# First version of a batched graph-attention block with residual and layer norm: five hand-synchronised engine programs, software-pipelined across batches

A Trainium2 kernel in raw Bass, reviewed for correctness before it was run.

## The reference

~~~python
import numpy as np
import jax
import jax.numpy as jnp
def _softmax(x, axis=-1):
    return jax.nn.softmax(x, axis=axis)
def _gelu(x):
    return jax.nn.gelu(x, approximate=True)
def _silu(x):
    return jax.nn.silu(x)
def _sigmoid(x):
    return jax.nn.sigmoid(x)
def _layernorm(x, axis=-1, eps=1e-05):
    m = jnp.mean(x, axis=axis, keepdims=True)
    v = jnp.var(x, axis=axis, keepdims=True)
    return (x - m) / jnp.sqrt(v + eps)
def _scatter_add(tgt, idx, src, axis=0):
    return tgt.at[idx].add(src)
def _segment_sum(src, seg, n):
    return jax.ops.segment_sum(src, seg, n)
kernel_name = 'mk_adj_resnorm_d1_adj_r2_34e60a'
def setup_inputs(seed: int=0):
    np.random.seed(seed)
    _w = jnp.asarray
    def _rec_inputs():
        import jax
        import jax.numpy as jnp
        _gk = jax.random.key(seed)
        x = -0.0002928 + 1 * jax.random.normal(jax.random.fold_in(_gk, 1), (16, 512, 256), jnp.float32)
        _a = jax.random.bernoulli(jax.random.fold_in(_gk, 2), 0.00390625, (16, 512, 512))
        _a = jnp.logical_or(_a, jnp.swapaxes(_a, -1, -2))
        _a = jnp.logical_or(_a, jnp.eye(512, dtype=bool))
        adj = _a.astype(jnp.int32)
        return (x, adj)
    x, adj = _rec_inputs()
    def _L0_gnn_setup():
        import jax, jax.numpy as jnp
        import numpy as np
        B, N, D = (8, 512, 256)
        NH = 8
        DK = D // NH
        key = jax.random.key(seed)
        ks = jax.random.split(key, 6)
        x = jax.random.normal(ks[0], (B, N, D), dtype=jnp.float32)
        adj = jax.random.randint(ks[1], (B, N, N), 0, 2, dtype=jnp.int32)
        adj = jnp.maximum(adj, jnp.eye(N, dtype=jnp.int32)[None])
        s = 1.0 / np.sqrt(D)
        Wq = jax.random.normal(ks[2], (D, D), dtype=jnp.float32) * s
        Wk = jax.random.normal(ks[3], (D, D), dtype=jnp.float32) * s
        Wv = jax.random.normal(ks[4], (D, D), dtype=jnp.float32) * s
        Wo = jax.random.normal(ks[5], (D, D), dtype=jnp.float32) * s
        return {'x': x, 'adj': adj, 'Wq': Wq, 'Wk': Wk, 'Wv': Wv, 'Wo': Wo}
    _L0_gnn_all = _L0_gnn_setup()
    _L0_gnn_in = {k: v for k, v in _L0_gnn_all.items() if k in ('Wq', 'Wk', 'Wv', 'Wo')}
    del _L0_gnn_all
    return {'x': x, 'adj': adj, 'L0_gnn_Wq': _L0_gnn_in['Wq'], 'L0_gnn_Wk': _L0_gnn_in['Wk'], 'L0_gnn_Wv': _L0_gnn_in['Wv'], 'L0_gnn_Wo': _L0_gnn_in['Wo']}
def reference(x, adj, L0_gnn_Wq, L0_gnn_Wk, L0_gnn_Wv, L0_gnn_Wo):
    import jax
    import jax.numpy as jnp
    def _L0_gnn_ref(x, adj, Wq, Wk, Wv, Wo):
        import jax, jax.numpy as jnp
        import numpy as np
        B, N, D = (8, 512, 256)
        NH = 8
        DK = D // NH
        b, n, d = x.shape
        sqrt_dk = jnp.asarray(np.sqrt(DK), dtype=x.dtype)
        def heads(t):
            return t.reshape(b, n, NH, DK).transpose(0, 2, 1, 3)
        q = heads(x @ Wq)
        k = heads(x @ Wk)
        v = heads(x @ Wv)
        scores = jnp.einsum('bhnd,bhmd->bhnm', q, k) / sqrt_dk
        mask = adj.astype(bool)[:, None]
        scores = jnp.where(mask, scores, -jnp.inf)
        attn = jax.nn.softmax(scores, axis=-1)
        out = jnp.einsum('bhnm,bhmd->bhnd', attn, v)
        out = out.transpose(0, 2, 1, 3).reshape(b, n, d)
        return jax.nn.relu(out) @ Wo
    x = _layernorm(x + _L0_gnn_ref(x, adj, L0_gnn_Wq, L0_gnn_Wk, L0_gnn_Wv, L0_gnn_Wo), axis=-1)
    return x
_drawn_inputs = setup_inputs
def setup_inputs(seed=0):
    import zlib
    import numpy as np
    out = dict(_drawn_inputs(seed))
    spreads = {}
    factors = {}
    for name, (base, spread) in spreads.items():
        noise = np.random.default_rng([zlib.crc32(name.encode()), seed]).standard_normal(out[name].shape)
        drawn = base * np.exp(spread * noise) if base else spread * noise
        out[name] = jnp.asarray(drawn.astype(out[name].dtype))
    for name, factor in factors.items():
        out[name] = (out[name] * factor).astype(out[name].dtype)
    return out
~~~

## The kernel

A first version; none has passed the check yet.

The kernel computes masked eight-head attention, the ReLU output projection, the residual and the layer norm for 16 batches, with every engine running its own program and counting semaphores ordering them. Scores come from a three-term float32r high/low split stacked to a contraction of 96. The mask is added and the row minimum taken in one vector instruction, and Exp yields the denominators. Projections, transposes and the previous batch's output work are slotted between the 32 score steps of the current batch, so that two PSUM work banks serve all of them and TensorE stays busy.

~~~python
from contextlib import ExitStack
import numpy as np
import concourse.bass as bass
from concourse import mybir
F32 = mybir.dt.float32
F32R = mybir.dt.float32r
BF16 = mybir.dt.bfloat16
I32 = mybir.dt.int32
ALU = mybir.AluOpType
ACT = mybir.ActivationFunctionType
P = 128
NEG_EDGE = 1.0e30
EPS = 1e-5
def build(nc, x, adj, wq, wk, wv, wo, out):
    B, N, D = x.shape
    NH, DK = 8, D // 8
    NT = N // P
    DT = D // P
    HG = P // DK
    NG = NH // HG
    GS = NT * HG
    STEPS = NG * GS
    AHEAD = 3
    SCALE = -1.0 / float(np.sqrt(DK))
    assert (NT, DT, HG, NG) == (4, 2, 4, 2)
    x_d = x.rearrange("b (t p) d -> b p t d", p=P)
    adj_d = adj.rearrange("b (t p) m -> b p t m", p=P)
    out_d = out.rearrange("b (t p) d -> b p t d", p=P)
    with ExitStack() as ctx:
        def sb(name, shape, dt=F32):
            return ctx.enter_context(nc.sbuf_tensor(name, shape, dt))
        def sem(name):
            return ctx.enter_context(nc.semaphore(name))
        def psum(name, shape):
            return ctx.enter_context(nc.psum_tensor(name, shape, F32))
        ident = sb("ident", [P, P])
        w_in = sb("w_in", [P, 3, DT, D])
        w_hi = sb("w_hi", [P, 3, DT, D], F32R)
        w_lo = sb("w_lo", [P, 3, DT, D], F32R)
        wo_sb = sb("wo_sb", [P, DT, D])
        x_in = sb("x_in", [P, NT, D])
        x_res = sb("x_res", [P, NT, D])
        adj_in = sb("adj_in", [P, NT, N], I32)
        mask = sb("mask", [P, NT, N], BF16)
        xt_hi = sb("xt_hi", [P, DT, N], F32R)
        xt_lo = sb("xt_lo", [P, DT, N], F32R)
        qk_hi = sb("qk_hi", [P, 2, N], F32R)
        qk_lo = sb("qk_lo", [P, 2, N], F32R)
        q_stack = sb("q_stack", [3 * DK, NH, N], F32R)
        k_stack = sb("k_stack", [3 * DK, NH, N], F32R)
        v_sb = sb("v_sb", [P, NT, D])
        masked_sc = sb("masked_sc", [P, 4, N])
        row_min = sb("row_min", [P, STEPS])
        probs = sb("probs", [P, 4, N])
        den = sb("den", [P, NG, GS])
        rden = sb("rden", [P, NG, GS])
        rden_x = sb("rden_x", [P, NG, GS, DK])
        rden_t = sb("rden_t", [P, N])
        probs_t = [sb(f"probs_t{g}", [P, HG, NT, N]) for g in range(NG)]
        relu_t = [sb(f"relu_t{g}", [P, N]) for g in range(NG)]
        z = sb("z", [P, NT, D])
        stats = sb("stats", [P, NT, 6])
        mean_var = sb("mean_var", [P, NT, 2])
        var_eps = sb("var_eps", [P, NT])
        rstd = sb("rstd", [P, NT])
        minus_half = sb("minus_half", [P, NT])
        out_sb = sb("out_sb", [P, NT, D])
        sc_ps = psum("sc_ps", [P, 2, N])
        tr_ps = psum("tr_ps", [P, 2, N])
        av_ps = psum("av_ps", [P, NG, N])
        work_ps = psum("work_ps", [P, 2, N])
        s_const = sem("s_const")
        s_w = sem("s_w")
        s_whi = sem("s_whi")
        s_wlo = sem("s_wlo")
        s_x = sem("s_x")
        s_xres = sem("s_xres")
        s_adj = sem("s_adj")
        s_mask = sem("s_mask")
        s_stack = [sem(f"s_stack{g}") for g in range(NG)]
        s_scored = sem("s_scored")
        s_masked = sem("s_masked")
        s_exped = sem("s_exped")
        s_turned = sem("s_turned")
        s_copied_a = sem("s_copied_a")
        s_copied_v = sem("s_copied_v")
        s_av = sem("s_av")
        s_recip = sem("s_recip")
        s_rdx = sem("s_rdx")
        s_rd = sem("s_rd")
        s_rdc = sem("s_rdc")
        s_relu = sem("s_relu")
        s_xt = sem("s_xt")
        s_xhi = sem("s_xhi")
        s_xlo = sem("s_xlo")
        s_qk = sem("s_qk")
        s_qkhi = sem("s_qkhi")
        s_qklo = sem("s_qklo")
        s_v = sem("s_v")
        s_vc = sem("s_vc")
        s_y = sem("s_y")
        s_z = sem("s_z")
        s_stats = sem("s_stats")
        s_aggr = sem("s_aggr")
        s_ve = sem("s_ve")
        s_rstd = sem("s_rstd")
        s_norm = sem("s_norm")
        s_out = sem("s_out")
        block = ctx.enter_context(nc.Block())
        def over_batches(eng, batch):
            batch(0, True, False)
            with eng.Fori(1, B - 1) as b:
                batch(b, False, False)
            batch(B - 1, False, True)
        def start_met(eng):
            eng.wait_ge(s_adj, 16)
        @block.sync
        def _(sp):
            def load_x(b):
                sp.dma_start(x_in[:], x_d[b]).then_inc(s_x, 16)
            def load_adj(b):
                sp.dma_start(adj_in[:], adj_d[b]).then_inc(s_adj, 16)
            def stack(g):
                for dst, which in ((q_stack, 0), (k_stack, 1)):
                    order = (qk_hi, qk_hi, qk_lo) if which == 0 else (qk_hi, qk_lo, qk_hi)
                    for r, part in enumerate(order):
                        for h in range(HG):
                            sp.dma_start(dst[r * DK:(r + 1) * DK, HG * g + h, :].bitcast(F32),
                                         part[h * DK:(h + 1) * DK, which, :].bitcast(F32)).then_inc(s_stack[g], 16)
            def stack_g0(b, first):
                sp.wait_ge(s_qkhi, 4 * b + 2)
                sp.wait_ge(s_qklo, 4 * b + 2)
                if not first:
                    sp.wait_ge(s_scored, STEPS * (b - 1) + GS)
                stack(0)
            load_x(0)
            for i, w in enumerate((wq, wk, wv)):
                sp.dma_start(w_in[:, i], w.rearrange("(c p) n -> p c n", p=P)).then_inc(s_w, 16)
            sp.dma_start(wo_sb[:], wo.rearrange("(c p) n -> p c n", p=P)).then_inc(s_w, 16)
            load_adj(0)
            stack_g0(0, True)
            def batch(b, first, last):
                if not last:
                    sp.wait_ge(s_xt, 2 * b + 2)
                    load_x(b + 1)
                    sp.wait_ge(s_mask, NT * b + NT)
                    load_adj(b + 1)
                sp.wait_ge(s_qkhi, 4 * b + 4)
                sp.wait_ge(s_qklo, 4 * b + 4)
                if not first:
                    sp.wait_ge(s_scored, STEPS * b)
                stack(1)
                if not first:
                    sp.wait_ge(s_z, NT * (b - 1)) if not isinstance(b, int) or b > 1 else None
                    sp.dma_start(x_res[:], x_d[b - 1]).then_inc(s_xres, 16)
                if not last:
                    stack_g0(b + 1, False)
                if not first:
                    sp.wait_ge(s_norm, NT * b)
                    sp.dma_start(out_d[b - 1], out_sb[:]).then_inc(s_out, 16)
            over_batches(sp, batch)
            sp.wait_ge(s_z, NT * (B - 1))
            sp.dma_start(x_res[:], x_d[B - 1]).then_inc(s_xres, 16)
            sp.wait_ge(s_norm, NT * B)
            sp.dma_start(out_d[B - 1], out_sb[:]).then_inc(s_out, 16)
            sp.wait_ge(s_out, 16 * B)
        @block.tensor
        def _(pe):
            def scores(b, s):
                g, t, h = s // GS, s % GS // HG, s % HG
                if s % GS == 0:
                    pe.wait_ge(s_stack[g], 24 * 16 * (b + 1))
                if not (isinstance(b, int) and b == 0 and s < 2):
                    pe.wait_ge(s_masked, STEPS * b + s - 1)
                pe.matmul(sc_ps[:, s % 2, :], q_stack[:, HG * g + h, t * P:(t + 1) * P],
                          k_stack[:, HG * g + h, :], start=True, stop=True).then_inc(s_scored, 1)
            def turn(b, s):
                if not (isinstance(b, int) and b == 0 and s < 2):
                    pe.wait_ge(s_copied_a if s % 2 == 0 else s_copied_v, STEPS // 2 * b + s // 2)
                pe.wait_ge(s_exped, STEPS * b + s + 1)
                for m in range(NT):
                    last = pe.transpose(tr_ps[:, s % 2, m * P:(m + 1) * P],
                                        probs[:, s % 4, m * P:(m + 1) * P], ident[:])
                last.then_inc(s_turned, 1)
            def turn_x(b, c):
                if c == 0:
                    pe.wait_ge(s_x, 16 * (b + 1))
                for t in range(NT):
                    last = pe.transpose(work_ps[:, (5 + c) % 2, t * P:(t + 1) * P],
                                        x_in[:, t, c * P:(c + 1) * P], ident[:])
                last.then_inc(s_xt, 1)
            def project_qk(which, g, bank, c):
                for n, (wp, xp) in enumerate(((w_hi, xt_hi), (w_hi, xt_lo), (w_lo, xt_hi))):
                    last = pe.matmul(work_ps[:, bank, :], wp[:, which, c, g * P:(g + 1) * P], xp[:, c, :],
                                     start=(c == 0 and n == 0), stop=(c == DT - 1 and n == 2))
                if c == DT - 1:
                    last.then_inc(s_qk, 1)
            def project_v(half, bank, i):
                t = 2 * half + i
                n = 0
                for c in range(DT):
                    for xp, wp in ((xt_hi, w_hi), (xt_lo, w_hi), (xt_hi, w_lo)):
                        last = pe.matmul(work_ps[:, bank, i * D:(i + 1) * D], xp[:, c, t * P:(t + 1) * P],
                                         wp[:, 2, c, :], start=(n == 0), stop=(n == 3 * DT - 1))
                        n += 1
                if i == 1:
                    last.then_inc(s_v, 1)
            def turn_rden(g, bank):
                for t in range(NT):
                    r = rden_x[:, g, t * HG:(t + 1) * HG, :].rearrange("p h d -> p (h d)")
                    last = pe.transpose(work_ps[:, bank, t * P:(t + 1) * P], r, ident[:])
                last.then_inc(s_rd, 1)
            def attend(g, m):
                for h in range(HG):
                    c0 = (HG * g + h) * DK
                    last = pe.matmul(av_ps[h * DK:(h + 1) * DK, g, :], v_sb[:, m, c0:c0 + DK],
                                     probs_t[g][:, h, m, :], start=(m == 0), stop=(m == NT - 1))
                if m == NT - 1:
                    last.then_inc(s_av, 1)
            def project_out(t, bank):
                for g in range(NG):
                    last = pe.matmul(work_ps[:, bank, 0:D], relu_t[g][:, t * P:(t + 1) * P], wo_sb[:, g, :],
                                     start=(g == 0), stop=(g == NG - 1))
                last.then_inc(s_y, 1)
            def all_copied(b):
                pe.wait_ge(s_copied_a, STEPS // 2 * b)
                pe.wait_ge(s_copied_v, STEPS // 2 * b)
            pe.wait_ge(s_const, 2)
            turn_x(0, 0)
            turn_x(0, 1)
            pe.wait_ge(s_whi, 3)
            pe.wait_ge(s_wlo, 3)
            pe.wait_ge(s_xhi, 2)
            pe.wait_ge(s_xlo, 2)
            for c in range(DT):
                project_qk(0, 0, 1, c)
            for c in range(DT):
                project_qk(1, 0, 0, c)
            for s in range(AHEAD):
                scores(0, s)
            def batch(b, first, last):
                for s in range(STEPS):
                    ahead = s + AHEAD
                    if ahead < STEPS:
                        scores(b, ahead)
                    elif not last:
                        scores(b + 1, ahead - STEPS)
                    turn(b, s)
                    if s == 0:
                        if first:
                            pe.wait_ge(s_qklo, 1)
                        else:
                            pe.wait_ge(s_z, NT * (b - 1) + 3)
                        project_qk(0, 1, 0, 0)
                    if s == 1:
                        project_qk(0, 1, 0, 1)
                    if s == 2:
                        if first:
                            pe.wait_ge(s_qklo, 2)
                        else:
                            pe.wait_ge(s_z, NT * (b - 1) + 4)
                        project_qk(1, 1, 1, 0)
                    if s == 3:
                        project_qk(1, 1, 1, 1)
                    if 4 <= s < 8 and not first:
                        if s == 4:
                            all_copied(b)
                            pe.wait_ge(s_relu, 2 * b - 2) if not isinstance(b, int) or b > 1 else None
                        attend(1, s - 4)
                    if s == 6 and not first:
                        pe.wait_ge(s_rdx, 2 * b)
                        pe.wait_ge(s_qklo, 4 * b + 3)
                        turn_rden(1, 0)
                    if s == 8:
                        pe.wait_ge(s_qklo, 4 * b + 4)
                        project_v(0, 1, 0)
                    if s == 9:
                        project_v(0, 1, 1)
                    if s == 10:
                        if first:
                            pe.wait_ge(s_qklo, 3)
                        else:
                            pe.wait_ge(s_rdc, 2 * b)
                        project_v(1, 0, 0)
                    if s == 11:
                        project_v(1, 0, 1)
                    if s == 12 and not last:
                        pe.wait_ge(s_vc, 2 * b + 1)
                        turn_x(b + 1, 0)
                    if s == 13 and not last:
                        pe.wait_ge(s_vc, 2 * b + 2)
                        turn_x(b + 1, 1)
                    if s == 14 and not first:
                        if last:
                            pe.wait_ge(s_vc, 2 * b + 1)
                        else:
                            pe.wait_ge(s_xlo, 2 * b + 3)
                        pe.wait_ge(s_relu, 2 * b)
                        project_out(0, 1)
                    if s == 15 and not first:
                        if last:
                            pe.wait_ge(s_vc, 2 * b + 2)
                        else:
                            pe.wait_ge(s_xlo, 2 * b + 4)
                        project_out(1, 0)
                    if s == 16 and not last:
                        pe.wait_ge(s_xhi, 2 * b + 4)
                        pe.wait_ge(s_xlo, 2 * b + 4)
                        if not first:
                            pe.wait_ge(s_z, NT * (b - 1) + 1)
                        project_qk(0, 0, 1, 0)
                    if s == 17 and not last:
                        project_qk(0, 0, 1, 1)
                    if s == 18 and not last:
                        if not first:
                            pe.wait_ge(s_z, NT * (b - 1) + 2)
                        project_qk(1, 0, 0, 0)
                    if s == 19 and not last:
                        project_qk(1, 0, 0, 1)
                    if s in (20, 22, 24, 26):
                        if s == 20:
                            pe.wait_ge(s_copied_a, STEPS // 2 * b + GS // 2)
                            pe.wait_ge(s_copied_v, STEPS // 2 * b + GS // 2)
                            pe.wait_ge(s_vc, 2 * b + 2)
                            if not first:
                                pe.wait_ge(s_relu, 2 * b - 1)
                        attend(0, (s - 20) // 2)
                    if s == 21:
                        pe.wait_ge(s_rdx, 2 * b + 1)
                        if not last:
                            pe.wait_ge(s_qklo, 4 * b + 5)
                        else:
                            pe.wait_ge(s_z, NT * (b - 1) + 1)
                        turn_rden(0, 1)
                    if s == 23 and not first:
                        if not last:
                            pe.wait_ge(s_qklo, 4 * b + 6)
                        else:
                            pe.wait_ge(s_z, NT * (b - 1) + 2)
                        project_out(2, 0)
                    if s == 25 and not first:
                        pe.wait_ge(s_rdc, 2 * b + 1)
                        project_out(3, 1)
            over_batches(pe, batch)
            all_copied(B)
            pe.wait_ge(s_relu, 2 * B - 2)
            for m in range(NT):
                attend(1, m)
            pe.wait_ge(s_rdx, 2 * B)
            pe.wait_ge(s_z, NT * (B - 1))
            turn_rden(1, 0)
            pe.wait_ge(s_relu, 2 * B)
            for t in range(NT):
                if t == 1:
                    pe.wait_ge(s_rdc, 2 * B)
                if t >= 2:
                    pe.wait_ge(s_z, NT * (B - 1) + t - 1)
                project_out(t, (t + 1) % 2)
        @block.scalar
        def _(act):
            def exp(b, s, first):
                g = s // GS
                if not first and s % GS == 0:
                    act.wait_ge(s_recip, 2 * b - 1 + g)
                if not (first and s < 4):
                    act.wait_ge(s_turned, STEPS * b + s - 3)
                act.wait_ge(s_masked, STEPS * b + s + 1)
                act.activation(probs[:, s % 4, :], masked_sc[:, s % 4, :], ACT.Exp,
                               bias=row_min[:, s:s + 1], scale=-1.0,
                               accum_out=den[:, g, s % GS:s % GS + 1]).then_inc(s_exped, 1)
            def copy_turned(b, s, first):
                g, t, h = s // GS, s % GS // HG, s % HG
                if s % GS == 0 and not first:
                    act.wait_ge(s_av, 2 * b - 1 + g)
                act.wait_ge(s_turned, STEPS * b + s + 1)
                act.copy(probs_t[g][:, h, :, t * P:(t + 1) * P],
                         tr_ps[:, s % 2, :].rearrange("p (m n) -> p m n", m=NT)).then_inc(s_copied_a, 1)
            def high_x(b, c):
                act.wait_ge(s_xt, 2 * b + c + 1)
                act.copy(xt_hi[:, c, :], work_ps[:, (5 + c) % 2, :]).then_inc(s_xhi, 1)
            def high_qk(b, which, g, bank, first):
                if not (first and g == 0):
                    act.wait_ge(s_stack[1 - g], 24 * 16 * (b + g))
                act.wait_ge(s_qk, 4 * b + 2 * g + which + 1)
                act.copy(qk_hi[:, which, :], work_ps[:, bank, :]).then_inc(s_qkhi, 1)
            def copy_v(b, half, bank, first):
                if not first:
                    act.wait_ge(s_av, 2 * b)
                act.wait_ge(s_v, 2 * b + half + 1)
                act.copy(v_sb[:, 2 * half:2 * half + 2, :].rearrange("p t d -> p (t d)"),
                         work_ps[:, bank, :]).then_inc(s_vc, 1)
            def copy_rden(n, bank):
                if not isinstance(n, int) or n > 0:
                    act.wait_ge(s_relu, n)
                act.wait_ge(s_rd, n + 1)
                act.copy(rden_t[:], work_ps[:, bank, :]).then_inc(s_rdc, 1)
            high_x(0, 0)
            high_x(0, 1)
            high_qk(0, 0, 0, 1, True)
            high_qk(0, 1, 0, 0, True)
            def batch(b, first, last):
                for s in range(STEPS):
                    exp(b, s, first)
                    if s == 0 and not first:
                        copy_turned(b - 1, STEPS - 2, isinstance(b, int) and b == 1)
                    if s % 2 == 0 and s >= 2:
                        copy_turned(b, s - 2, first)
                    if s == 4:
                        high_qk(b, 0, 1, 0, first)
                    if s == 6:
                        high_qk(b, 1, 1, 1, first)
                    if s == 9 and not first:
                        copy_rden(2 * b - 1, 0)
                    if s == 12:
                        copy_v(b, 0, 1, first)
                    if s == 14:
                        copy_v(b, 1, 0, first)
                    if s == 15 and not last:
                        high_x(b + 1, 0)
                    if s == 16 and not last:
                        high_x(b + 1, 1)
                    if s == 20 and not last:
                        high_qk(b + 1, 0, 0, 1, False)
                    if s == 22 and not last:
                        high_qk(b + 1, 1, 0, 0, False)
                    if s == 24:
                        copy_rden(2 * b, 1)
            over_batches(act, batch)
            copy_turned(B - 1, STEPS - 2, False)
            copy_rden(2 * B - 1, 0)
        @block.vector
        def _(dve):
            def mask_and_min(b, s, first):
                g, t = s // GS, s % GS // HG
                if g == 0 and s % HG == 0:
                    dve.wait_ge(s_mask, NT * b + t + 1)
                if not (first and s < 4):
                    dve.wait_ge(s_exped, STEPS * b + s - 3)
                dve.wait_ge(s_scored, STEPS * b + s + 1)
                start_met(dve)
                dve.tensor_tensor_reduce(masked_sc[:, s % 4, :], sc_ps[:, s % 2, :], mask[:, t, :],
                                         1.0, 3.0e38, ALU.add, ALU.min,
                                         row_min[:, s:s + 1]).then_inc(s_masked, 1)
            def copy_turned(b, s, first):
                g, t, h = s // GS, s % GS // HG, s % HG
                if s % GS == 1 and not first:
                    dve.wait_ge(s_av, 2 * b - 1 + g)
                dve.wait_ge(s_turned, STEPS * b + s + 1)
                dve.tensor_copy(probs_t[g][:, h, :, t * P:(t + 1) * P],
                                tr_ps[:, s % 2, :].rearrange("p (m n) -> p m n", m=NT)).then_inc(s_copied_v, 1)
            def low_x(b, c):
                dve.wait_ge(s_xhi, 2 * b + c + 1)
                dve.tensor_tensor(xt_lo[:, c, :], work_ps[:, (5 + c) % 2, :],
                                  xt_hi[:, c, :].bitcast(F32), ALU.subtract).then_inc(s_xlo, 1)
            def low_qk(b, which, g, bank, first):
                if not (first and g == 0):
                    dve.wait_ge(s_stack[1 - g], 24 * 16 * (b + g))
                dve.wait_ge(s_qkhi, 4 * b + 2 * g + which + 1)
                dve.tensor_tensor(qk_lo[:, which, :], work_ps[:, bank, :],
                                  qk_hi[:, which, :].bitcast(F32), ALU.subtract).then_inc(s_qklo, 1)
            def invert(b, g, first):
                if not first:
                    dve.wait_ge(s_rdx, 2 * b - 1 + g)
                dve.wait_ge(s_exped, STEPS * b + GS * (g + 1))
                dve.reciprocal(rden[:, g, :], den[:, g, :]).then_inc(s_recip, 1)
            def relu(b, g, first):
                dve.wait_ge(s_rdc, 2 * b + g + 1)
                dve.wait_ge(s_av, 2 * b + g + 1)
                if not first:
                    dve.wait_ge(s_y, NT * b)
                dve.scalar_tensor_tensor(out=relu_t[g][:], in0=av_ps[:, g, :], scalar=0.0, in1=rden_t[:],
                                         op0=ALU.max, op1=ALU.mult).then_inc(s_relu, 1)
            def add_residual(b, t, bank, first):
                if t == 0:
                    dve.wait_ge(s_xres, 16 * (b + 1))
                    if not first:
                        dve.wait_ge(s_norm, NT * b)
                dve.wait_ge(s_y, NT * b + t + 1)
                dve.tensor_tensor(z[:, t, :], work_ps[:, bank, 0:D], x_res[:, t, :],
                                  ALU.add).then_inc(s_z, 1)
            def node_stats(b, t):
                dve.wait_ge(s_z, NT * b + t + 1)
                dve.bn_stats(stats[:, t, :], z[:, t, :]).then_inc(s_stats, 1)
            def node_mean_var(b):
                for t in range(NT):
                    dve.wait_ge(s_stats, NT * b + t + 1)
                    start_met(dve)
                    dve.bn_aggr(mean_var[:, t, :], stats[:, t, :]).then_inc(s_aggr, 1)
            dve.wait_ge(s_w, 4 * 16)
            for i, c in enumerate((SCALE, 1.0, 1.0)):
                dve.tensor_scalar(w_hi[:, i], w_in[:, i], c, None, ALU.mult).then_inc(s_whi, 1)
            for i, c in enumerate((SCALE, 1.0, 1.0)):
                dve.wait_ge(s_whi, i + 1)
                dve.scalar_tensor_tensor(out=w_lo[:, i], in0=w_in[:, i], scalar=c,
                                         in1=w_hi[:, i].bitcast(F32), op0=ALU.mult,
                                         op1=ALU.subtract).then_inc(s_wlo, 1)
            low_x(0, 0)
            low_x(0, 1)
            low_qk(0, 0, 0, 1, True)
            low_qk(0, 1, 0, 0, True)
            def batch(b, first, last):
                one = isinstance(b, int) and b == 1
                for s in range(STEPS):
                    mask_and_min(b, s, first)
                    if s in (0, 2) and not first:
                        copy_turned(b - 1, STEPS - 3 + s, one)
                    if s % 2 == 0 and s >= 4:
                        copy_turned(b, s - 3, first)
                    if s == 1 and not first:
                        invert(b - 1, 1, one)
                    if s == 5:
                        low_qk(b, 0, 1, 0, first)
                    if s == 7:
                        low_qk(b, 1, 1, 1, first)
                    if s == 11 and not first:
                        relu(b - 1, 1, one)
                    if s == 17:
                        invert(b, 0, first)
                        if not last:
                            low_x(b + 1, 0)
                    if s == 18 and not last:
                        low_x(b + 1, 1)
                    if s == 19 and not first:
                        add_residual(b - 1, 0, 1, one)
                    if s == 20 and not first:
                        add_residual(b - 1, 1, 0, one)
                    if s == 21 and not last:
                        low_qk(b + 1, 0, 0, 1, False)
                    if s == 23 and not last:
                        low_qk(b + 1, 1, 0, 0, False)
                    if s in (25, 26) and not first:
                        node_stats(b - 1, s - 25)
                    if s == 27 and not first:
                        add_residual(b - 1, 2, 0, one)
                    if s == 29:
                        if not first:
                            add_residual(b - 1, 3, 1, one)
                            node_stats(b - 1, 2)
                    if s == 31:
                        if not first:
                            node_stats(b - 1, 3)
                            node_mean_var(b - 1)
                        relu(b, 0, first)
            over_batches(dve, batch)
            for s in (STEPS - 3, STEPS - 1):
                copy_turned(B - 1, s, False)
            invert(B - 1, 1, False)
            relu(B - 1, 1, False)
            for t in range(NT):
                add_residual(B - 1, t, (t + 1) % 2, False)
            for t in range(NT):
                node_stats(B - 1, t)
            node_mean_var(B - 1)
        @block.gpsimd
        def _(pool):
            pool.memset(ident[:], 0.0).then_inc(s_const, 1)
            pool.wait_ge(s_const, 1)
            pool.affine_select(out=ident[:], in_=ident[:], compare_op=ALU.not_equal, fill=1.0, base=0,
                               pattern=[[-1, P]], channel_multiplier=1).then_inc(s_const, 1)
            pool.memset(minus_half[:], -0.5).then_inc(s_const, 1)
            def make_mask(b, t, first):
                if t == 0:
                    pool.wait_ge(s_adj, 16 * (b + 1))
                if not first:
                    pool.wait_ge(s_masked, STEPS * (b - 1) + GS + HG * (t + 1))
                start_met(pool)
                pool.tensor_scalar(mask[:, t, :], adj_in[:, t, :], 0.0, NEG_EDGE, ALU.is_equal,
                                   ALU.mult).then_inc(s_mask, 1)
            def spread_rden(b, g, first):
                if not first:
                    pool.wait_ge(s_rd, 2 * b - 1 + g)
                pool.wait_ge(s_recip, 2 * b + g + 1)
                start_met(pool)
                pool.tensor_copy(rden_x[:, g], rden[:, g, :].unsqueeze(2).broadcast_to([P, GS, DK])
                                 ).then_inc(s_rdx, 1)
            def normalise(b, first):
                pool.wait_ge(s_aggr, NT * (b + 1))
                start_met(pool)
                pool.tensor_scalar(var_eps[:], mean_var[:, :, 1], EPS, None, ALU.add).then_inc(s_ve, 1)
                pool.wait_ge(s_ve, b + 1)
                pool.tensor_tensor(rstd[:], var_eps[:], minus_half[:], ALU.pow).then_inc(s_rstd, 1)
                pool.wait_ge(s_rstd, b + 1)
                if not first:
                    pool.wait_ge(s_out, 16 * b)
                start_met(pool)
                for t in range(NT):
                    pool.tensor_scalar(out_sb[:, t, :], z[:, t, :], mean_var[:, t, 0:1], rstd[:, t:t + 1],
                                       ALU.subtract, ALU.mult).then_inc(s_norm, 1)
            for t in range(NT):
                make_mask(0, t, True)
            pool.wait_ge(s_const, 3)
            def batch(b, first, last):
                if not first:
                    spread_rden(b - 1, 1, isinstance(b, int) and b == 1)
                spread_rden(b, 0, first)
                if not last:
                    for t in range(NT):
                        make_mask(b + 1, t, False)
                if not first:
                    normalise(b - 1, isinstance(b, int) and b == 1)
            over_batches(pool, batch)
            spread_rden(B - 1, 1, False)
            normalise(B - 1, False)
_INS = ["x", "adj", "L0_gnn_Wq", "L0_gnn_Wk", "L0_gnn_Wv", "L0_gnn_Wo"]
def kernel(**inputs):
    import numpy as _np
    import concourse.bacc as _bacc
    from concourse import mybir as _mybir
    from concourse.bass_utils import run_bass_kernel_spmd as _run
    nc = _bacc.Bacc("TRN2", target_bir_lowering=False, num_devices=1)
    arrays, args = {}, []
    for name in _INS:
        a = _np.ascontiguousarray(inputs[name])
        arrays[f"in_{name}"] = a
        args.append(nc.dram_tensor(f"in_{name}", a.shape, _mybir.dt.from_np(a.dtype), kind="ExternalInput").ap())
    shape = inputs["x"].shape
    o = nc.dram_tensor("out_0", shape, _mybir.dt.float32, kind="ExternalOutput").ap()
    build(nc, *args, o)
    r = _run(nc, [arrays], core_ids=[0])
    return r.results[0]["out_0"]
~~~

## The check

The check is the build for the chip, then a run in the instruction-level simulator with its race detector on. The run must end, and the outputs must be finite and agree with the reference within bounds. The ways it can end:

A. it passes
B. a data race: two accesses to the same memory (SBUF, PSUM or DRAM) that nothing orders, a PSUM bank conflict among them
C. a semaphore race: a wait that different increments can meet, or an increment or clear that is not ordered with a wait and can change what the wait sees
D. deadlock or hang: instructions wait on each other for ever, whether the build finds the cycle, the simulator stops, or the run times out
E. NaN or inf turns up in an output or on the way
F. wrong values: finite, but they differ from the reference by more than the check allows
G. a read of memory that was never written or still holds another tile's data, or an access out of bounds
H. the build refuses the kernel: no space, an operand or instruction that the hardware rules do not allow, or a check of the builder such as low-precision accumulation
I. the chip stops the program with an error

## The review, before the run

**Work banks across batches (least trusted).** `work_ps` has two banks, shared by the x transposes, q/k/v projections, reciprocal transposes and `project_out`. Reuse is guarded by counts on `s_xlo`, `s_qklo`, `s_vc`, `s_rdc` and `s_z`.

`s_z` is incremented only in `add_residual`. In trip b the vector engine calls `add_residual(b - 1, t, ...)` at steps 19, 20, 27 and 29, and nothing in trip 0. So `s_z` enters trip b at no more than 4(b-1) and leaves it at 4b. Most waits fit this:
- Steps 16 and 18 wait for `NT * (b - 1) + 1` and `+ 2`, after `project_out(0, 1)` and `project_out(1, 0)` of the same trip.
- The `x_res` reload waits for `NT * (b - 1)`.
- The tail's `NT * (B - 1) + t - 1` also fits.

Step 0 does not fit. Before `project_qk(0, 1, 0, 0)` TensorE runs `pe.wait_ge(s_z, NT * (b - 1) + 3)`. The last `project_out` in bank 0 was in trip b-1, for batch b-2, so the matching count is `NT * (b - 2) + 3`. Step 2 has the same shift with `+ 4`.

With b = 1:
- TensorE issues `scores(1, 3)` and `turn(1, 0)`, then waits for `s_z >= 3` while `s_z` is 0.
- The third increment needs `s_y >= 3`, from `project_out(2, 0)` at step 23 of this same TensorE trip.
- `project_out(0, 1)` at step 14 is also behind the wait, as is `attend(1, ...)`, which feeds `s_relu`.

VectorE goes on through `mask_and_min` step 3 and stops at step 4, which needs `s_scored >= 37` when 36 is the most issued. No other engine increments `s_z`, so nothing can release TensorE.

**Does trip 0 get that far?** Its step-0 and step-2 waits take the `first` branch (`s_qklo` 1 and 2).
- The count 1 looks short for bank 0. However, `scores(0, 0)` already waited for `s_stack[0] >= 384`, and SP issued those DMAs only after `s_qklo >= 2`. It is ordered.
- Step 13 waits for `s_vc >= 2`, which ScalarE reaches at its step 14. That needs scores 14 and turn 12, both issued.
- Step 16 waits for `s_xlo >= 4`, which VectorE reaches at step 18. That needs scores 18, issued at TensorE step 15.
- Step 31 needs mask (1, 0) and the copy of step 29, both reachable.

**Score ring, safe.** `scores` waits for the mask of step s-2, for two `sc_ps` banks. `mask_and_min` waits for exp s-4, and exp waits for turn s-4, for four slots. Copies are 16 even on ScalarE and 16 odd on VectorE per batch, the late ones carried into the next trip; counts match `STEPS // 2 * b`.

**DMA counts, safe.** A stack is 24 DMAs, so 384 per batch, and waits take the full total. The next stack(0) follows `s_scored`, which implies the earlier total arrived. `x_in`, `adj_in` and `mask` are reloaded after `s_xt`, `s_mask` and `s_masked` prove their readers done.

**PSUM.** 2+2+2+2 banks fill the eight. The four heads in `attend` interleave groups in separate 32-partition quadrants. The Trainium skill's PSUM page says a starting matmul clears accumulate bits per bank and quadrant, so these groups are independent. `project_v` finishes one half before starting the other.

**Space and initialisation.** SBUF sums to about 191 KiB per partition, below the usable 208 KiB. All 96 stack rows are written before use.

**Numerics.** The negative scale makes `row_min` minus the row maximum, so Exp stays at or below one. Masked entries go to exp(-1e30) = 0, and the self-edge keeps the denominator positive. The reciprocal is positive, so applying it after ReLU is right.

**Remaining doubt.** The build could refuse an operand form: float32r stacks filled by bitcast DMAs, `tensor_tensor_reduce` with min, or pow on GpSimd. `s_const` takes two unseparated Pool increments, harmless if they complete in order.

A 1%, B 4%, C 3%, D 80%, E 1%, F 2%, G 1%, H 7%, I 1%.

Forecast: D.

## The result

The version deadlocked.

~~~text
DeadlockException: Deadlock detected!
simulate(): machine quiescent with 14 timeline(s) still parked — deadlock:
  core 0 I-169: parked on SemWait { wait: SyncWait { sync_type: semaphore, id: 126, ant_name: Some("s_qkhi"), wait_mode: sem_ge_reg, wait_value: None, wait_reg: Some("SP_tmp_160") }, receive_overhead_ns: 0 }
  core 0 I-1804: parked on DeviceAcquire { device: Engine { engine: Activation, component: WAIT_STAGE }, role: OTHER, parts: DeviceParts { mask: 65535, mode: 0 } }
  core 0 I-1804: parked on SemWait { wait: SyncWait { sync_type: semaphore, id: 111, ant_name: Some("s_masked"), wait_mode: sem_ge_reg, wait_value: None, wait_reg: Some("Activation_tmp_1801") }, receive_overhead_ns: 8 }
  core 0 I-1806: parked on DeviceAcquire { device: Engine { engine: Activation, component: WAIT_STAGE }, role: OTHER, parts: DeviceParts { mask: 65535, mode: 0 } }
  core 0 I-2444: parked on SemWait { wait: SyncWait { sync_type: semaphore, id: 110, ant_name: Some("s_scored"), wait_mode: sem_ge_reg, wait_value: None, wait_reg: Some("DVE_tmp_2441") }, receive_overhead_ns: 11 }
  core 0 I-3053: parked on SemWait { wait: SyncWait { sync_type: semaphore, id: 117, ant_name: Some("s_recip"), wait_mode: sem_ge_reg, wait_value: None, wait_reg: Some("Pool_tmp_3050") }, receive_overhead_ns: 8 }
  core 0 I-3169: parked on DeviceAcquire { device: Engine { engine: Activation, component: WAIT_STAGE }, role: OTHER, parts: DeviceParts { mask: 65535, mode: 0 } }
  core 0 I-687: parked on DeviceAcquire { device: Engine { engine: PE, component: WAIT_STAGE }, role: OTHER, parts: DeviceParts { mask: 65535, mode: 0 } }
  core 0 I-687: parked on SemWait { wait: SyncWait { sync_type: semaphore, id: 131, ant_name: Some("s_z"), wait_mode: sem_ge_reg, wait_value: None, wait_reg: Some("PE_tmp_684") }, receive_overhead_ns: 29 }
  core 0 I-688: parked on DeviceAcquire { device: Engine { engine: PE, component: WAIT_STAGE }, role: OTHER, parts: DeviceParts { mask: 65535, mode: 0 } }
  core 0 I-689: parked on DeviceAcquire { device: Engine { engine: PE, component: WAIT_STAGE }, role: OTHER, parts: DeviceParts { mask: 65535, mode: 0 } }
  core 0 I-691: parked on DeviceAcquire { device: Engine { engine: PE, component: WAIT_STAGE }, role: OTHER, parts: DeviceParts { mask: 65535, mode: 0 } }
  Core 0: DVE waits for PE, PE waits for DVE.
  The program has branches, so an instruction said to be still to come may never run.
[cut]
~~~

## The repair

A later version passed the same check. Against the failing version:

~~~diff
--- before.py
+++ after.py
@@ -112,8 +112,8 @@
             with eng.Fori(1, B - 1) as b:
                 batch(b, False, False)
             batch(B - 1, False, True)
-        def start_met(eng):
-            eng.wait_ge(s_adj, 16)
+        def start_met(instruction):
+            return instruction.wait_op(s_const, 1, "sem-ge")
         @block.sync
         def _(sp):
             def load_x(b):
@@ -127,34 +127,28 @@
                         for h in range(HG):
                             sp.dma_start(dst[r * DK:(r + 1) * DK, HG * g + h, :].bitcast(F32),
                                          part[h * DK:(h + 1) * DK, which, :].bitcast(F32)).then_inc(s_stack[g], 16)
-            def stack_g0(b, first):
-                sp.wait_ge(s_qkhi, 4 * b + 2)
+            def stack_g0(b):
                 sp.wait_ge(s_qklo, 4 * b + 2)
-                if not first:
-                    sp.wait_ge(s_scored, STEPS * (b - 1) + GS)
                 stack(0)
             load_x(0)
             for i, w in enumerate((wq, wk, wv)):
                 sp.dma_start(w_in[:, i], w.rearrange("(c p) n -> p c n", p=P)).then_inc(s_w, 16)
             sp.dma_start(wo_sb[:], wo.rearrange("(c p) n -> p c n", p=P)).then_inc(s_w, 16)
             load_adj(0)
-            stack_g0(0, True)
+            stack_g0(0)
             def batch(b, first, last):
                 if not last:
                     sp.wait_ge(s_xt, 2 * b + 2)
                     load_x(b + 1)
                     sp.wait_ge(s_mask, NT * b + NT)
                     load_adj(b + 1)
-                sp.wait_ge(s_qkhi, 4 * b + 4)
                 sp.wait_ge(s_qklo, 4 * b + 4)
-                if not first:
-                    sp.wait_ge(s_scored, STEPS * b)
                 stack(1)
                 if not first:
-                    sp.wait_ge(s_z, NT * (b - 1)) if not isinstance(b, int) or b > 1 else None
+                    sp.wait_ge(s_z, NT * (b - 1))
                     sp.dma_start(x_res[:], x_d[b - 1]).then_inc(s_xres, 16)
                 if not last:
-                    stack_g0(b + 1, False)
+                    stack_g0(b + 1)
                 if not first:
                     sp.wait_ge(s_norm, NT * b)
                     sp.dma_start(out_d[b - 1], out_sb[:]).then_inc(s_out, 16)
@@ -248,24 +242,22 @@
                     turn(b, s)
                     if s == 0:
                         if first:
-                            pe.wait_ge(s_qklo, 1)
+                            pe.wait_ge(s_qklo, 2)
                         else:
-                            pe.wait_ge(s_z, NT * (b - 1) + 3)
+                            pe.wait_ge(s_z, NT * (b - 1))
                         project_qk(0, 1, 0, 0)
                     if s == 1:
                         project_qk(0, 1, 0, 1)
                     if s == 2:
-                        if first:
-                            pe.wait_ge(s_qklo, 2)
-                        else:
-                            pe.wait_ge(s_z, NT * (b - 1) + 4)
+                        if not first:
+                            pe.wait_ge(s_rdc, 2 * b - 1)
                         project_qk(1, 1, 1, 0)
                     if s == 3:
                         project_qk(1, 1, 1, 1)
                     if 4 <= s < 8 and not first:
                         if s == 4:
                             all_copied(b)
-                            pe.wait_ge(s_relu, 2 * b - 2) if not isinstance(b, int) or b > 1 else None
+                            pe.wait_ge(s_relu, 2 * b - 2)
                         attend(1, s - 4)
                     if s == 6 and not first:
                         pe.wait_ge(s_rdx, 2 * b)
@@ -390,8 +382,7 @@
                 act.copy(v_sb[:, 2 * half:2 * half + 2, :].rearrange("p t d -> p (t d)"),
                          work_ps[:, bank, :]).then_inc(s_vc, 1)
             def copy_rden(n, bank):
-                if not isinstance(n, int) or n > 0:
-                    act.wait_ge(s_relu, n)
+                act.wait_ge(s_relu, n)
                 act.wait_ge(s_rd, n + 1)
                 act.copy(rden_t[:], work_ps[:, bank, :]).then_inc(s_rdc, 1)
             high_x(0, 0)
@@ -402,7 +393,7 @@
                 for s in range(STEPS):
                     exp(b, s, first)
                     if s == 0 and not first:
-                        copy_turned(b - 1, STEPS - 2, isinstance(b, int) and b == 1)
+                        copy_turned(b - 1, STEPS - 2, False)
                     if s % 2 == 0 and s >= 2:
                         copy_turned(b, s - 2, first)
                     if s == 4:
@@ -437,10 +428,9 @@
                 if not (first and s < 4):
                     dve.wait_ge(s_exped, STEPS * b + s - 3)
                 dve.wait_ge(s_scored, STEPS * b + s + 1)
-                start_met(dve)
-                dve.tensor_tensor_reduce(masked_sc[:, s % 4, :], sc_ps[:, s % 2, :], mask[:, t, :],
-                                         1.0, 3.0e38, ALU.add, ALU.min,
-                                         row_min[:, s:s + 1]).then_inc(s_masked, 1)
+                start_met(dve.tensor_tensor_reduce(
+                    masked_sc[:, s % 4, :], sc_ps[:, s % 2, :], mask[:, t, :], 1.0, 3.0e38,
+                    ALU.add, ALU.min, row_min[:, s:s + 1])).then_inc(s_masked, 1)
             def copy_turned(b, s, first):
                 g, t, h = s // GS, s % GS // HG, s % HG
                 if s % GS == 1 and not first:
@@ -484,8 +474,7 @@
             def node_mean_var(b):
                 for t in range(NT):
                     dve.wait_ge(s_stats, NT * b + t + 1)
-                    start_met(dve)
-                    dve.bn_aggr(mean_var[:, t, :], stats[:, t, :]).then_inc(s_aggr, 1)
+                    start_met(dve.bn_aggr(mean_var[:, t, :], stats[:, t, :])).then_inc(s_aggr, 1)
             dve.wait_ge(s_w, 4 * 16)
             for i, c in enumerate((SCALE, 1.0, 1.0)):
                 dve.tensor_scalar(w_hi[:, i], w_in[:, i], c, None, ALU.mult).then_inc(s_whi, 1)
@@ -499,21 +488,20 @@
             low_qk(0, 0, 0, 1, True)
             low_qk(0, 1, 0, 0, True)
             def batch(b, first, last):
-                one = isinstance(b, int) and b == 1
                 for s in range(STEPS):
                     mask_and_min(b, s, first)
                     if s in (0, 2) and not first:
-                        copy_turned(b - 1, STEPS - 3 + s, one)
+                        copy_turned(b - 1, STEPS - 3 + s, False)
                     if s % 2 == 0 and s >= 4:
                         copy_turned(b, s - 3, first)
                     if s == 1 and not first:
-                        invert(b - 1, 1, one)
+                        invert(b - 1, 1, False)
                     if s == 5:
                         low_qk(b, 0, 1, 0, first)
                     if s == 7:
                         low_qk(b, 1, 1, 1, first)
                     if s == 11 and not first:
-                        relu(b - 1, 1, one)
+                        relu(b - 1, 1, False)
                     if s == 17:
                         invert(b, 0, first)
                         if not last:
@@ -521,9 +509,9 @@
                     if s == 18 and not last:
                         low_x(b + 1, 1)
                     if s == 19 and not first:
-                        add_residual(b - 1, 0, 1, one)
+                        add_residual(b - 1, 0, 1, False)
                     if s == 20 and not first:
-                        add_residual(b - 1, 1, 0, one)
+                        add_residual(b - 1, 1, 0, False)
                     if s == 21 and not last:
                         low_qk(b + 1, 0, 0, 1, False)
                     if s == 23 and not last:
@@ -531,10 +519,10 @@
                     if s in (25, 26) and not first:
                         node_stats(b - 1, s - 25)
                     if s == 27 and not first:
-                        add_residual(b - 1, 2, 0, one)
+                        add_residual(b - 1, 2, 0, False)
                     if s == 29:
                         if not first:
-                            add_residual(b - 1, 3, 1, one)
+                            add_residual(b - 1, 3, 1, False)
                             node_stats(b - 1, 2)
                     if s == 31:
                         if not first:
@@ -563,41 +551,37 @@
                     pool.wait_ge(s_adj, 16 * (b + 1))
                 if not first:
                     pool.wait_ge(s_masked, STEPS * (b - 1) + GS + HG * (t + 1))
-                start_met(pool)
-                pool.tensor_scalar(mask[:, t, :], adj_in[:, t, :], 0.0, NEG_EDGE, ALU.is_equal,
-                                   ALU.mult).then_inc(s_mask, 1)
+                start_met(pool.tensor_scalar(mask[:, t, :], adj_in[:, t, :], 0.0, NEG_EDGE, ALU.is_equal,
+                                             ALU.mult)).then_inc(s_mask, 1)
             def spread_rden(b, g, first):
                 if not first:
                     pool.wait_ge(s_rd, 2 * b - 1 + g)
                 pool.wait_ge(s_recip, 2 * b + g + 1)
-                start_met(pool)
-                pool.tensor_copy(rden_x[:, g], rden[:, g, :].unsqueeze(2).broadcast_to([P, GS, DK])
-                                 ).then_inc(s_rdx, 1)
+                start_met(pool.tensor_copy(rden_x[:, g], rden[:, g, :].unsqueeze(2).broadcast_to([P, GS, DK]))
+                          ).then_inc(s_rdx, 1)
             def normalise(b, first):
                 pool.wait_ge(s_aggr, NT * (b + 1))
-                start_met(pool)
-                pool.tensor_scalar(var_eps[:], mean_var[:, :, 1], EPS, None, ALU.add).then_inc(s_ve, 1)
+                start_met(pool.tensor_scalar(var_eps[:], mean_var[:, :, 1], EPS, None, ALU.add)).then_inc(s_ve, 1)
                 pool.wait_ge(s_ve, b + 1)
                 pool.tensor_tensor(rstd[:], var_eps[:], minus_half[:], ALU.pow).then_inc(s_rstd, 1)
                 pool.wait_ge(s_rstd, b + 1)
                 if not first:
                     pool.wait_ge(s_out, 16 * b)
-                start_met(pool)
                 for t in range(NT):
-                    pool.tensor_scalar(out_sb[:, t, :], z[:, t, :], mean_var[:, t, 0:1], rstd[:, t:t + 1],
-                                       ALU.subtract, ALU.mult).then_inc(s_norm, 1)
+                    start_met(pool.tensor_scalar(out_sb[:, t, :], z[:, t, :], mean_var[:, t, 0:1],
+                                                 rstd[:, t:t + 1], ALU.subtract, ALU.mult)).then_inc(s_norm, 1)
             for t in range(NT):
                 make_mask(0, t, True)
             pool.wait_ge(s_const, 3)
             def batch(b, first, last):
                 if not first:
-                    spread_rden(b - 1, 1, isinstance(b, int) and b == 1)
+                    spread_rden(b - 1, 1, False)
                 spread_rden(b, 0, first)
                 if not last:
                     for t in range(NT):
                         make_mask(b + 1, t, False)
                 if not first:
-                    normalise(b - 1, isinstance(b, int) and b == 1)
+                    normalise(b - 1, False)
             over_batches(pool, batch)
             spread_rden(B - 1, 1, False)
             normalise(B - 1, False)
~~~

## Which parts matter

Each of these was run through the same check:

- the repair without its part at lines 393 to 488 (from `if not isinstance(n, int) or n > 0:`) of the failing version: passed the check
- the repair without its part at lines 502 to 510 (from `one = isinstance(b, int) and b == 1`) of the failing version: passed the check
- the repair without its part at lines 573 to 600 (from `start_met(pool)`) of the failing version: passed the check

## Why

The cause is two TensorE waits that ask for residual sums one batch too new.

`s_z` is incremented only in `add_residual`. In trip b the vector engine calls `add_residual(b - 1, t, ...)` at steps 19, 20, 27 and 29. Trip 0 adds nothing, so when TensorE enters trip b, `s_z` is at most 4(b-1).

In code order on TensorE, the waiter comes first. At `s == 0` the trip runs `pe.wait_ge(s_z, NT * (b - 1) + 3)`, and at `s == 2` the same with `+ 4`. The matmuls that make those increments possible, `project_out(0, 1)` to `project_out(3, 1)`, stand at steps 14, 15, 23 and 25 of the same trip. The step-0 wait needs the third sum, which needs `project_out(2, 0)` at step 23.

In trip 1, the first trip with this branch, the step-0 wait asks for 3 and `s_z` is 0. By then TensorE has issued `scores(1, 3)`, so `s_scored` can reach 36.

- VectorE reaches `mask_and_min` of step 4, which needs 37. Its third residual sum stands later, at step 27. So VectorE waits for TensorE and TensorE waits for VectorE, as the tool says.
- ScalarE's `exp` of step 4 needs `s_masked` 37 and has 36.
- SP waits before `stack(1)` for `s_qkhi` 8 and has 6, because the projection behind the stuck wait never ran.
- GpSimd's `spread_rden(1, 0, ...)` needs `s_recip` 3, from VectorE step 17.

These five semaphore names are the ones in the printed part of the message. It prints registers instead of values, so the trip and step come from this count.

The repair removes the cycle in the TensorE part. Step 0 now waits for `NT * (b - 1)`, the four sums of batch b-2, whose `project_out` matmuls ran in the trip before. That frees both banks of `project_out` results. Step 2 now waits for `s_rdc, 2 * b - 1`, so bank 1's reciprocal transpose from the previous trip has been copied. `s_z` does not cover this reader in trip 1, where no `project_out` has followed it in bank 1. Both counts come from work earlier in the program, so this cures the fault. Changing step 0 alone would leave step 2 asking for 4 in trip 1 while `s_z` is 0 (not run).

The runs show that the parts at lines 393 to 488, 502 to 510 and 573 to 600 are each unnecessary: the repair passes without any one of them. `one` could be true only for a Python integer 1, while the integer batches are 0 and B-1, so replacing it with `False` changes nothing.

The SP lines dropped two kinds of wait. `s_qkhi` is implied by `s_qklo`, since `low_qk` waits for it. The `s_scored` counts follow from TensorE's order before the projections. They are not on the cycle, nor is the first-trip change from 1 to 2 on `s_qklo`.

The evidence does not settle whether the TensorE part alone would pass. No run leaves it out or applies it alone, and the SP part and the new `start_met` definition were not run separately.

## On a chip

Yes: the same semaphore counts would never be reached, so the kernel would hang until the runtime's execution timeout. This rests on the code's counts and on the Trainium skill's page "Debugging Trainium Hangs", which names unsatisfiable semaphore waits as a cause of hangs; no chip run is shown.

## The review in hindsight

The review named the fault and the letter. The deciding step was to count `s_z` on entry to a trip, "no more than 4(b-1)", and to place the step-0 wait ahead of `project_out(2, 0)` at step 23 of the same TensorE trip. It also walked trip 0 to its end, so the hang was placed in trip 1, and its prediction of `s_scored` 36 against 37 agrees with VectorE being parked on `s_scored` in the message, which prints no values.

One flaw is real but small. For step 2 it wrote "the same shift with `+ 4`", as if `project_out` were always bank 1's last user. In trip 1 that shifted count is 0, and the last user of bank 1 is `turn_rden(0, 1)` of trip 0, which `copy_rden` reads. The shifted wait would not have named that reader; the repair waits on `s_rdc` instead. In-order ScalarE work before `turn(1, 2)` may have ordered the two anyway (not run).

## What to carry to other kernels

In a hand-synchronised pipeline that carries work across trips, write down each semaphore's value on entry to a trip and find the increment that meets each wait. If that increment depends on the waiting engine's own later code, the program hangs. For a reused bank, name its actual last readers, and do this separately for the first trips, where some users have not run yet.
